# A change to a kernel

A Trainium2 kernel in raw Bass. Each change is traced through the code before it is run; then its result is given, and at the end why.

## The inputs

From the reference program:

~~~python
kernel_name = 'mk_cond_seq_d4_seqx_r4_c81b8e'
~~~

The reference program's inputs, by name, type and shape:

~~~text
x: float32 [4, 512, 288]
cond_1152: float32 [4, 288]
L0_cond_w_adaln: float32 [288, 1728]
L0_cond_b_adaln: float32 [1728]
L0_cond_w_qkv: float32 [288, 864]
L0_cond_b_qkv: float32 [864]
L0_cond_w_proj: float32 [288, 288]
L0_cond_b_proj: float32 [288]
L0_cond_w_gate: float32 [288, 4]
L0_cond_w1: float32 [4, 288, 1152]
L0_cond_b1: float32 [4, 1152]
L0_cond_w2: float32 [4, 1152, 288]
L0_cond_b2: float32 [4, 288]
L1_cond_P: float32 [288, 64]
L1_cond_W: float32 [2016, 288]
L1_cond_b: float32 [2016]
L2_cond_w_mod: float32 [288, 1728]
L2_cond_b_mod: float32 [1728]
L2_cond_w_qkv: float32 [288, 864]
L2_cond_b_qkv: float32 [864]
L2_cond_g_q: float32 [18]
L2_cond_g_k: float32 [18]
L2_cond_w_proj: float32 [288, 288]
L2_cond_b_proj: float32 [288]
L2_cond_w1: float32 [288, 1152]
L2_cond_b1: float32 [1152]
L2_cond_w2: float32 [1152, 288]
L2_cond_b2: float32 [288]
L3_cond_W_qkv: float32 [288, 864]
L3_cond_b_qkv: float32 [864]
L3_cond_W_proj: float32 [288, 288]
L3_cond_b_proj: float32 [288]
L3_cond_W_fc1: float32 [288, 1152]
L3_cond_b_fc1: float32 [1152]
L3_cond_W_fc2: float32 [1152, 288]
L3_cond_b_fc2: float32 [288]
L3_cond_W_ada: float32 [288, 1728]
L3_cond_b_ada: float32 [1728]
~~~

## The kernel

This version passes the check below. Parts that the changes do not touch are left out, as marked.

~~~python
from contextlib import ExitStack
import numpy as np
import concourse.bass as bass
from concourse import mybir
F32 = mybir.dt.float32
BF16 = mybir.dt.bfloat16
ALU = mybir.AluOpType
ACT = mybir.ActivationFunctionType
AX_X = mybir.AxisListType.X
P = 128
B, N, C = 4, 512, 288
TB = N // P
# ... lines 13 to 16 left out
NH, HD = 16, C // 16
G = 4
NG = NH // G
GW = G * HD
HP = 32
# ... lines 22 to 27 left out
KM = 6 * HD
KS = KM + 3
# ... lines 30 to 33 left out
RING = 3
OS = 6
AHEAD, LEAD = 20, 24
HIGH, MIDDLE, LOW = range(3)
# ... lines 38 to 45 left out
A_QT = A_KT + RING * G * N * 2
A_SPL = A_QT + RING * G * N * 2
# ... lines 48 to 51 left out
A_MT = A_RB + 2 * N * 4
# ... lines 53 to 64 left out
        self.sem, self.per = sem, per
    def at(self, turn, k):
        return turn * self.per + (k + CREDIT)
def tiles_until(beat):
    if beat < 0:
# ... lines 70 to 80 stand in the diff
    elif u + 1 < B:
        at += [(k, ("T1", u + 1, c)) for c, k in enumerate((3, 4, 6))]
        at += [(k, ("QK", u + 1, c)) for c, k in enumerate((12, 13, 18, 19, 31))]
# ... lines 84 to 90 stand in the diff
def job_order():
    order = []
    for l in range(len(LAYERS)):
        first = [("T1", 0, c) for c in range(NC3)]
        v0, qk0 = [("V", 0, t) for t in range(TB)], [("QK", 0, c) for c in range(5)]
        if l == 1:
            first += [(w, 0, t) for t in range(TB) for w in "qk"] + v0
            first += [("T1", 1, c) for c in range(NC3)] + qk0 + [(w, 1, t) for t in range(TB) for w in "qk"]
        else:
            first += qk0 + v0
        first += [("M", 0)]
        last = [("P", B - 1, t) for t in range(TB)] + [("T2", B - 1, c) for c in range(NC3)]
# ... lines 103 to 106 left out
JOB = {job: i for i, job in enumerate(job_order())}
def norm_order():
    order = []
    for l in range(len(LAYERS)):
        kinds = ([("T1", 2), ("T1", 3), ("T2", 0)] if l == 1 else [("T1", 2), ("T2", 0), ("T1", 3)])
# ... lines 112 to 121 stand in the diff
    up, lo = [], []
    b = 1
# ... lines 124 to 135 left out
    before = np.broadcast_to((e[None] < e[:, None]).astype(np.float32).reshape(1, E * E), (P, E * E))
# ... lines 137 to 139 left out
def build(nc, dram):
    ctx = ExitStack()
    with ctx:
        def sb(name, shape, dt=F32):
            return ctx.enter_context(nc.sbuf_tensor(name, shape, dt))
        def sem(name):
            return ctx.enter_context(nc.semaphore(name))
# ... lines 147 to 161 left out
        xhat = sb("xhat", [P, TB, C])
# ... lines 163 to 167 left out
        before = sb("before", [P, E * E])
# ... lines 169 to 175 left out
        meanvar = sb("meanvar", [P, TB, 2])
        var_eps = sb("var_eps", [P, 2, TB])
        rstd = sb("rstd", [P, TB])
# ... lines 179 to 194 left out
        def at(base, n, dt=F32, p=P):
            a = arena[0:p, base // 4:base // 4 + (n * (2 if dt == BF16 else 4) + 3) // 4]
            return a.bitcast(BF16) if dt == BF16 else a
# ... lines 198 to 200 left out
        qT = [at(A_QT + i * G * N * 2, G * N, BF16).rearrange("p (h n) -> p h n", h=G) for i in range(RING)]
# ... lines 202 to 209 left out
        mT = [at(A_MT + i * N * 2, N, BF16, p=3 * G) for i in range(2)]
# ... lines 211 to 272 left out
        parts_of = {w: [nc.dram_tensor(f"{w}_parts{i}", [C, 6, N], BF16, kind="Internal").ap() for i in range(2)] for w in "qk"}
        den = [nc.dram_tensor(f"inverse_sums{i}", [G, N], F32, kind="Internal").ap() for i in range(2)]
# ... lines 275 to 310 left out
        ln_rstd = signal("pool", "ln_rstd", 1)
        ln_xhat = signal("dve", "ln_normalised", TB)
        ln_T = signal("pe", "ln_transposed", NC3)
        x_mm = [sem(f"side_bank_filled_{i}") for i in range(2)]
        x_free = [sem(f"side_bank_read_{i}") for i in range(2)]
# ... lines 316 to 322 stand in the diff
        max_mm = sem("max_scores")
# ... lines 324 to 326 left out
        mT_done = sem("max_rows_copied")
        s_mrows = [sem(f"max_rows_loaded_{i}") for i in range(2)]
# ... lines 329 to 374 left out
        def after(eng, s, count):
            if count > 0:
                eng.wait_ge(s, count)
# ... lines 378 to 388 left out
        def _(sp):
# ... lines 390 to 409 left out
            def store_part(n, c, kind):
                k = 5 * n + c
                i = k % 2
                sp.wait_ge((hi_done, mid_done, lo_done)[kind], k + 1)
                part = (part_h, part_m, part_l)[kind][i]
# ... lines 415 to 428 stand in the diff
                        sp.wait_ge(s_heads[i % RING], 32 * (i // RING + 1))
            def load_heads(l, gl):
                n, g = divmod(NG * B * l + gl, NG)
# ... lines 432 to 444 stand in the diff
            def store_inverses(i):
                sp.wait_ge(recip, i + 1)
                sp.dma_start(den[i % 2].rearrange("h (b c) -> (h b) c", c=N // HP), rc[i % 2][:, :]).then_inc(s_rec[i % 2], 16)
            def spread_inverses(i):
                sp.wait_ge(s_rec[i % 2], 16 * (i // 2 + 1))
                after(sp, o_ready, i - 1)
                sp.dma_start(rb[i % 2], den[i % 2].unsqueeze(1).to_broadcast([G, HP, N])).then_inc(s_rb[i % 2], 16)
            def store_pair(n, c):
                for kind in (HIGH, MIDDLE, LOW):
                    for k in (c, c + 1):
                        store_part(n, k, kind)
            def attention(l):
                n0, i0 = B * l, NG * B * l
                sp.wait_ge(ones_set, l + 1)
                for i in range(RING):
                    sp.dma_start(kT[i][KM:KS, :, :], mT[0]).then_inc(s_ones, 16)
# ... lines 461 to 464 left out
                for kind in (HIGH, MIDDLE, LOW):
# ... lines 466 to 472 stand in the diff
                i = i0 + NG * B - 1
# ... lines 474 to 476 left out
            def unit_group(l, u, g, more, shift):
                gl = NG * u + g
# ... lines 479 to 484 stand in the diff
                    scratch_free(n)
                    store_pair(n, 0)
                if gl:
                    store_inverses(i - 1)
                    spread_inverses(i - 1)
# ... lines 490 to 507 stand in the diff
            sp.dma_start(before[:, :], dram["c_before"]).then_inc(s_const, 16)
# ... lines 509 to 553 left out
        def _(pool):
# ... lines 555 to 558 left out
            nc.gpsimd.memset(consts[:, TB:2 * TB], EPS)
# ... lines 560 to 577 stand in the diff
                nc.gpsimd.tensor_copy(silu_b, silu[:, :, :].rearrange("p c b -> p (c b)").unsqueeze(2).to_broadcast([CH, NC3 * B, P])).then_inc(s_silu_b, 1)
            def lower_parts(l, u, c):
                n = B * l + u
# ... lines 581 to 588 stand in the diff
                pool.wait_ge(s_rb[i % 2], 16 * (i // 2 + 1))
# ... lines 590 to 594 left out
            def square(l, u, t):
                wait_read(pool, l, "q", u, t)
                wait_read(pool, l, "k", u, t)
                after(pool, sq_read, TB * u + t)
                nc.gpsimd.tensor_tensor(squares, qk[:, t, :], qk[:, t, :], ALU.mult).then_inc(sq_done, 1)
            def scale_heads(u):
                pool.wait_ge(inv_done, u + 1)
                for t in range(TB):
                    heads = qk[:, t, :].rearrange("p (h c) -> p h c", c=HD)
                    nc.gpsimd.tensor_tensor(heads, heads, head_inv[:, t, :].unsqueeze(2).to_broadcast([P, 2 * NH, HD]),
                                            ALU.mult).then_inc(qk_ready, 1)
            def plain_unit(l, u):
                i0, more = NG * (B * l + u), u + 1 < B
                if u:
                    divide_sums(i0 - 1)
                if more:
                    for c in range(4):
                        lower_parts(l, u + 1, c)
                if u:
                    add_projected(l, u - 1, 0)
                divide_sums(i0)
                if u:
                    add_projected(l, u - 1, 1)
                if more:
                    lower_parts(l, u + 1, 4)
# ... lines 620 to 635 stand in the diff
                if u:
                    divide_sums(i0 - 1)
                if more:
                    for c in range(2, 5):
                        lower_parts(l, u + 1, c)
                if u:
                    add_projected(l, u - 1, 0)
                divide_sums(i0)
# ... lines 644 to 651 left out
                if u + 2 < B:
# ... lines 653 to 661 stand in the diff
                divide_sums(i0 + 2)
            def attention(l):
# ... lines 664 to 666 left out
                nc.gpsimd.memset(mT[0], 1.0).then_inc(ones_set, 1)
# ... lines 668 to 670 left out
                    nc.gpsimd.memset(v[:, :, HD + 1:HP], 0.0).then_inc(s_init, 1)
# ... lines 672 to 678 stand in the diff
                    for t in range(TB):
                        square(l, 1, t)
                    scale_heads(1)
# ... lines 682 to 688 stand in the diff
                    if l == 1:
                        normed_unit(l, u)
                    else:
                        plain_unit(l, u)
# ... lines 693 to 702 stand in the diff
            for j in range(D):
                pool.wait_ge(hh_mm.sem, hh_mm.at(j, 0))
                settle()
# ... lines 706 to 715 stand in the diff
        def _(act):
            grant_credit(act, "act")
            def modulated(l, kind, u, c):
                m = NORM[l, kind, u]
                bank = filled(act, l, kind, u, c)
                k = 0 if kind == "T1" else 2
                if kind == "T2":
                    dst = h2T[:, c, u * N:(u + 1) * N]
                else:
                    dst = hT[:, c, :]
                    if u or l:
                        filled(act, *((l, "V", u - 1, TB - 1) if u else (l - 1, "V", B - 1, TB - 1)))
                nc.scalar.activation(dst, bank, ACT.Identity, bias=modT[:, k, c, u:u + 1],
                                     scale=modT[:, k + 1, c, u:u + 1]).then_inc(bank_free(l, kind, u, c), 1)
            def rows_modulated(l, kind, u):
                for c in range(NC3):
                    modulated(l, kind, u, c)
            def high_part(l, u, c):
# ... lines 734 to 740 stand in the diff
                act.wait_ge(av_done, TB * (i + 1))
# ... lines 742 to 745 left out
            def copy_max_rows(l, gl):
                i = NG * B * l + gl
                bank = filled(act, l, "M", gl)
                after(act, s_mrows[i % 2], 16 * (i // 2))
                if gl < 2:
                    act.wait_ge(s_ones, 16 * RING * (l + 1))
# ... lines 752 to 757 stand in the diff
            def exponent(l, beat):
# ... lines 759 to 761 left out
                if beat % G == 0:
                    after(act, av_done, step - 1)
                j = beat % G
                nc.scalar.activation(pT[:, step % 2, j * N:(j + 1) * N], ps[:, k % 3, :], ACT.Exp, scale=SCALE).then_inc(exp_done, 1)
            def beside(l, beat):
                u, b = divmod(beat, 64)
                g, r = divmod(b, 16)
                gl = NG * u + g
# ... lines 770 to 784 stand in the diff
                    if more and b in (4, 5, 7):
# ... lines 786 to 793 stand in the diff
                elif l == 1:
                    act.wait_ge(rt_z.sem, rt_z.at(B, 0))
                act.wait_ge(s_attw[l], 80 if l == 1 else 64)
                after(act, f2_mm.sem, f2_mm.at(ITER0[l], 0))
                rows_modulated(l, "T1", 0)
                if l == 1:
                    deviation(0)
                    rows_modulated(l, "T1", 1)
                for c in range(5):
                    high_part(l, 0, c)
# ... lines 804 to 810 left out
                rows_modulated(l, "T2", B - 1)
            def mlp(l, e):
                b1 = experts[e % 2][3]
                act.wait_ge(s_mlpw[WSET[l] + e], 64)
                for b in range(B):
                    q = b + (ITER0[l] + B * e)
                    for k, m in enumerate(FC1_ORDER):
# ... lines 818 to 842 left out
        def _(dve):
# ... lines 844 to 847 left out
            def row_sums(m, u, t):
                v.bn_stats(stats[:, t, :], x[:, u * TB + t, :]).then_inc(ln_stats.sem, 1)
            def row_moments(m):
                dve.wait_ge(ln_xhat.sem, ln_xhat.at(m, 0))
                for t in range(TB):
                    dve.wait_ge(ln_stats.sem, ln_stats.at(m, t + 1))
                    settle()
                    v.bn_aggr(meanvar[:, t, :], stats[:, t, :]).then_inc(ln_mv.sem, 1)
            def moments(l, kind, u):
# ... lines 857 to 862 stand in the diff
                bank = filled(dve, l, "QK", u, c)
                dve.wait_ge(hi_done, k + 1)
                after(dve, lo_done, k - 1)
                v.scalar_tensor_tensor(out=rest[i][:, 0:w], in0=bank[:, 0:w], scalar=qk_col[:, c:c + 1], in1=part_h[i][:, 0:w],
                                       op0=ALU.mult if l == 1 else ALU.add,
                                       op1=ALU.subtract).then_inc(bank_free(l, "QK", u, c), 1)
            def keep_values(l, u, t):
                n = B * l + u
                bank = filled(dve, l, "V", u, t)
                if t == 0:
                    after(dve, av_done, NG * TB * (n - 1))
                    dve.wait_ge(s_init, 4 + 2 * l)
                dst = vals[n % 2][:, t, :].rearrange("p (h c) -> p h c", c=HP)[:, :, 0:HD]
                v.tensor_tensor(dst, bank[:, 0:C].rearrange("p (h c) -> p h c", c=HD),
# ... lines 877 to 883 left out
            def split_maxima(l, gl):
                i = NG * B * l + gl
                m, parts = mx[gl % 2], mp[i % 2][:, :].rearrange("p (t a j) -> p t a j", a=3, j=G)
# ... lines 887 to 889 left out
                after(dve, mT_done, i - 1)
                v.tensor_scalar(neg[0], rows, -1.0, None, ALU.mult).then_inc(m_step, 1)
                dve.wait_ge(m_step, 3 * i + 1)
                v.scalar_tensor_tensor(out=left, in0=rows, scalar=-1.0, in1=neg[0], op0=ALU.mult,
                                       op1=ALU.subtract).then_inc(m_step, 1)
# ... lines 895 to 897 left out
                v.tensor_tensor(neg[2], left, neg[1], ALU.subtract).then_inc(m_ready, 1)
            def invert_sums(i):
                dve.wait_ge(s_den[i % 2], 16 * (i // 2 + 1))
                after(dve, s_rec[i % 2], 16 * (i // 2))
# ... lines 902 to 905 left out
                v.tensor_tensor(tmp[:, t % 2, :], bank[:, 0:C], gates[:, u, 0, :], ALU.mult).then_inc(bank_free(l, "P", u, t), 1)
# ... lines 907 to 928 left out
            def variance(u):
                dve.wait_ge(sq_read, TB * (u + 1))
                after(dve, inv_done, u)
# ... lines 932 to 944 left out
            def center_weights():
# ... lines 946 to 952 left out
                for flat in (*(w_qkv[:, c, 0:2 * C] for c in range(NC3)), b_qk[:, :]):
                    heads = flat.rearrange("p (h c) -> p h c", c=HD)
                    step(v.tensor_reduce(sums_of, heads, AX_X, ALU.add))
                    step(v.scalar_tensor_tensor(out=heads, in0=sums_of.unsqueeze(2).to_broadcast([P, 2 * NH, HD]),
                                                scalar=-1.0 / HD, in1=heads, op0=ALU.mult, op1=ALU.add))
                assert count[0] == CENTER_STEPS, count
            def beside(l, beat):
                u, b = divmod(beat, 64)
                g, r = divmod(b, 16)
                gl = NG * u + g
                more, ahead = u + 1 < B, u + 2 < B
                if r == 9 and gl:
                    invert_sums(NG * B * l + gl - 1)
                if l == 1:
                    if more and b in (4, 5, 6, 7):
                        keep_values(l, u + 1, b - 4)
                    if ahead and b < TB:
# ... lines 970 to 977 stand in the diff
                        keep_qk(l, u + 2, (30, 35, 40, 46).index(b))
                    if u and b in (29, 36, 41, 45):
                        new_row_sums(l, u - 1, (29, 36, 41, 45).index(b))
                    if u and b == 47:
                        row_moments(NORM[l, "T2", u - 1])
                    if ahead and b in (34, 39, 44, 55):
                        sum_squares(u + 2, (34, 39, 44, 55).index(b))
                    if ahead and b == 56:
                        variance(u + 2)
                    if ahead and b == 58:
                        inverse_deviation(u + 2)
                else:
                    if more and b in (16, 17, 22, 23, 33):
                        remainder(l, u + 1, (16, 17, 22, 23, 33).index(b))
                    if more and b in (38, 39, 47, 48):
                        keep_values(l, u + 1, (38, 39, 47, 48).index(b))
                    if u and b in (25, 30, 35, 41):
                        gate_projected(l, u - 1, (25, 30, 35, 41).index(b))
                    if u and b in (28, 32, 37, 44):
# ... lines 997 to 1006 stand in the diff
                dve.wait_ge(s_attw[l], 80 if l == 1 else 64)
                if l == 1:
# ... lines 1009 to 1012 left out
                    sum_squares(0, TB - 1)
# ... lines 1014 to 1020 stand in the diff
                    for t in range(TB):
# ... lines 1022 to 1025 left out
                                split_maxima(l, 0)
                        sum_squares(1, t)
# ... lines 1028 to 1034 stand in the diff
                        keep_values(l, 0, t)
                    for k in range(AHEAD):
# ... lines 1037 to 1045 left out
                invert_sums(NG * B * (l + 1) - 1)
                for t in range(TB):
# ... lines 1048 to 1053 stand in the diff
                b2 = experts[e % 2][2]
                xt = x[:, b * TB + t, :]
# ... lines 1056 to 1065 left out
            def mods(l, k):
                if k == 0:
                    dve.wait_ge(s_modw[l], 48)
                    if l:
                        for c in range(NC3):
                            wait_read(dve, l - 1, "T2", B - 1, c)
# ... lines 1072 to 1074 left out
                    v.tensor_tensor(flat, psM[:, 0, 0:4 * NC3 * B].rearrange("p (k b) -> p k b", b=B),
                                    mod_bias[:, l, :].unsqueeze(2).to_broadcast([P, 4 * NC3, B]), ALU.add).then_inc(s_modstep, 1)
# ... lines 1077 to 1123 left out
            def householder(j):
# ... lines 1125 to 1131 left out
                def after(k):
                    dve.wait_ge(hh_step.sem, hh_step.at(j, k))
# ... lines 1134 to 1160 left out
            def qr_stage(k):
# ... lines 1162 to 1174 left out
                elif k == 2:
# ... lines 1176 to 1179 left out
                    step(v.tensor_copy(inv, e64.unsqueeze(1).to_broadcast([D, 2, D])))
                elif k < 15 and k % 2:
                    step(v.tensor_copy(prod, pair))
                elif k < 15:
                    step(v.tensor_tensor(inv, inv, pair, ALU.subtract))
# ... lines 1185 to 1197 left out
            def rotation():
# ... lines 1199 to 1204 left out
                step(v.tensor_tensor(half_e, ex.rearrange("p (i n) -> p i n", n=D)[:, B:2 * B, :],
                                     e64.unsqueeze(1).to_broadcast([D, B, D]), ALU.subtract))
# ... lines 1207 to 1209 left out
                for b in range(B):
# ... lines 1211 to 1214 left out
                        dve.wait_ge(rt_mm.sem, rt_mm.at(b, t + 1))
                        v.tensor_tensor(xt, psS[:, t, 0:C], xt, ALU.add).then_inc(rt_add.sem, 1)
# ... lines 1217 to 1222 stand in the diff
                count = [start]
                def step(ins):
# ... lines 1225 to 1227 left out
                if part == 0:
                    dve.wait_ge(s_skew_in, 16)
                    step(v.tensor_tensor(A[:, :, :], A[:, :, :], sign.unsqueeze(1).to_broadcast([D, B, D]), ALU.mult))
                    step(v.tensor_reduce(hs[:, 10:14], A[:, :, :], AX_X, ALU.add, apply_absolute_value=True))
                    step(v.tensor_reduce(hs[:, 14:15], hs[:, 10:14], AX_X, ALU.max))
                elif part == 1:
                    dve.wait_ge(s_norm_pe, 1)
                    step(v.tensor_reduce(junk[0:1, 0:1], psT[0:1, 0:D], AX_X, ALU.max))
                else:
# ... lines 1237 to 1247 left out
                    step(v.tensor_copy(ex.rearrange("p (i n) -> p i n", n=D), eye[0:D, 0:D].unsqueeze(1).to_broadcast([D, 2 * B, D])))
                    assert count[0] == NORM_STEPS, count
            def series_term(i):
                dve.wait_ge(ho_mm.sem, ho_mm.at(i, 1))
                v.scalar_tensor_tensor(out=ex.rearrange("p (i n) -> p i n", n=D), in0=psT[0:D, :].rearrange("p (i n) -> p i n", n=D),
                                       scalar=over_k[:, bass.ds(i, 1)], in1=eye[0:D, 0:D].unsqueeze(1).to_broadcast([D, 2 * B, D]),
                                       op0=ALU.mult, op1=ALU.add).then_inc(ho_dve.sem, 1)
            def squaring(i):
                dve.wait_ge(sq_dve.sem, sq_dve.at(i, 0))
                dve.wait_ge(sq_mm.sem, sq_mm.at(i, 1))
                v.tensor_tensor(ex_t, psT[0:D, :], ex, ALU.subtract).then_inc(sq_t.sem, 1)
# ... lines 1259 to 1266 left out
            dve.wait_ge(s_eye, 3)
            v.tensor_tensor(silu[:, :, :], cond[:, :, :], silu_t[:, :, :], ALU.mult).then_inc(s_silu, 1)
# ... lines 1269 to 1275 stand in the diff
                v.tensor_tensor(v_skew[:, i * 512:(i + 1) * 512], psS[0:B, i % 4, :], b_skew[:, i * 512:(i + 1) * 512],
                                ALU.add).then_inc(s_skew_v, 1)
# ... lines 1278 to 1314 left out
            for b in range(B):
# ... lines 1316 to 1322 stand in the diff
            dve.wait_ge(s_mlpw[WSET[2]], 64)
# ... lines 1324 to 1328 left out
        def _(pe):
# ... lines 1330 to 1333 left out
            def mods(l, k):
                if k == 0:
# ... lines 1336 to 1341 left out
                    for i, col in enumerate((0, 1, 3, 4)):
# ... lines 1343 to 1372 left out
            def rows_transposed(l, kind, u, c):
                m = NORM[l, kind, u]
                bank = open_bank(l, kind, u, c)
                pe.wait_ge(ln_xhat.sem, ln_xhat.at(m + 1, 0))
                for t in range(TB):
                    if c < 2:
                        last = nc.tensor.transpose(bank[:, t * P:(t + 1) * P], xhat[:, t, c * P:(c + 1) * P], eye[:, :])
                    else:
                        for r in range(0, P, RS):
                            last = mmul(bank[r:r + RS, t * P:(t + 1) * P], xhat[:, t, 2 * P:C], eye[:, :], start=True, stop=True)
                last.then_inc(bank_filled(l, kind, u, c), 1)
                if c == NC3 - 1:
                    pe.wait_ge(x_mm[JOB[l, kind, u, c] % 2], JOB[l, kind, u, c] // 2 + 1)
                    pe.sem_inc(ln_T.sem, NC3)
            def input_ready(l, u):
                for c in range(NC3):
                    wait_read(pe, l, "T1", u, c)
            def project_qk(l, u, c):
# ... lines 1391 to 1400 left out
                if c % 2:
                    for i in (c - 1, c):
                        w, f = CHUNKS[i]
                        col, r = f + (C if w == "k" else 0), RS * (i % 2)
                        mmul(side_bank(l, "QK", u, i), w_qkv[r:r + RS, 2, col:col + P], hT[r:r + RS, 2, :],
                             start=False, stop=True).then_inc(bank_filled(l, "QK", u, i), 1)
            def last_columns(l, u, bank):
# ... lines 1408 to 1414 left out
                last.then_inc(bank_filled(l, "QK", u, 4), 1)
# ... lines 1416 to 1434 left out
            def heads_transposed(l, u, c):
                bank = open_bank(l, "QK", u, c)
                if c == 0:
                    pe.wait_ge(qk_ready, TB * (u + 1))
                for t in range(TB):
                    if c < 4:
                        w, f = CHUNKS[c]
                        col = f + (C if w == "k" else 0)
                        last = nc.tensor.transpose(bank[:, t * P:(t + 1) * P], qk[:, t, col:col + P], eye[:, :])
                    else:
                        for j in range(2):
                            r, o, col = 2 * RS * (t // 2) + RS * j, P * (t % 2), 2 * P + C * j
                            last = mmul(bank[r:r + RS, o:o + P], qk[:, t, col:col + RS], eye[:, :], start=True, stop=True)
                last.then_inc(bank_filled(l, "QK", u, c), 1)
            def max_rows(l, gl):
                i = NG * B * l + gl
                bank = open_bank(l, "M", gl).bitcast(BF16)
                pe.wait_ge(m_ready, i + 1)
                for t in range(TB):
                    last = nc.tensor.transpose(bank[0:3 * G, t * P:(t + 1) * P], mp[i % 2][:, 3 * G * t:3 * G * (t + 1)], eye16[:, :])
                last.then_inc(bank_filled(l, "M", gl), 1)
            def max_scores(l, k):
# ... lines 1457 to 1459 left out
                if k % 16 == 0:
                    pe.wait_ge(s_heads[n % RING], 32 * (n // RING + 1))
# ... lines 1462 to 1464 left out
            def scores(l, beat):
                k = 256 * l + beat
                n, (kb, j) = k // 16, divmod(beat % 16, G)
                if beat % 16 == 0:
                    pe.wait_ge(s_mrows[n % 2], 16 * (n // 2 + 1))
                after(pe, exp_done, k - 2)
                mmul(ps[:, k % 3, :], kT[n % RING][0:KS, j, kb * P:(kb + 1) * P], qT[n % RING][0:KS, j, :],
                     start=True, stop=True).then_inc(s_mm, 1)
            def values(l, step):
# ... lines 1474 to 1476 left out
                if kb == 0:
                    after(pe, o_raw, n)
# ... lines 1479 to 1494 left out
            def gate_product(u):
                bank = open_bank(0, "GATE", u, 0)
                for c in range(NC3):
                    wait_read(pe, 0, "T2", u, c)
# ... lines 1499 to 1504 left out
            def beside(l, beat):
                u, b = divmod(beat, 64)
# ... lines 1507 to 1519 stand in the diff
                        project(l, u - 1, (24, 31, 36, 41).index(b))
                    if ahead and b in (28, 33, 38, 43):
# ... lines 1522 to 1529 stand in the diff
                    if more and b in (12, 13, 18, 19, 31):
                        project_qk(l, u + 1, (12, 13, 18, 19, 31).index(b))
                    if u and b in (23, 28, 33, 39):
# ... lines 1533 to 1540 stand in the diff
                pe.wait_ge(s_attw[l], 80 if l == 1 else 64)
                pe.wait_ge(s_mod, 9 * (l + 1))
                pe.wait_ge(s_ones, 16 * RING * (l + 1))
                if l == 1:
                    pe.wait_ge(s_center, CENTER_STEPS)
                for c in range(NC3):
                    rows_transposed(l, "T1", 0, c)
                if l == 1:
# ... lines 1549 to 1553 left out
                    for c in range(NC3):
                        rows_transposed(l, "T1", 1, c)
                    for c in range(5):
                        heads_transposed(l, 0, c)
# ... lines 1558 to 1569 left out
                max_rows(l, 0)
# ... lines 1571 to 1580 left out
                for c in range(NC3):
                    rows_transposed(l, "T2", B - 1, c)
                if l == 0:
                    gate_product(B - 1)
            def mlp(l, e):
                pe.wait_ge(s_mlpw[WSET[l] + e], 64)
                if e == 0:
                    for c in range(NC3):
                        wait_read(pe, l, "T2", B - 1, c)
# ... lines 1590 to 1840 left out
~~~

## The check

Each version is built for the chip and then run in the instruction-level simulator with its race detector on. The run must end, and the outputs must be finite and agree with the reference within bounds. A version can fail by a data race, a semaphore race, a deadlock, NaN or inf, wrong values, a read of memory that it has not written, or a refusal by the build. The simulator fills memory that was never written with NaN and refuses most reads of bytes that still belong to an earlier tile.

## Change 1, to the kernel above

~~~diff
--- before.py
+++ after.py
@@ -70,11 +70,11 @@
         return AHEAD
     return min(16 * TB * NG, AHEAD + 1 + beat + min((beat + 1) // 2, LEAD - AHEAD))
 def unit_jobs(l, u):
-    at = [(10 + 16 * g, ("M", 4 * u + g + 1)) for g in range(NG) if 4 * u + g + 1 < B * NG]
+    at = [(9 + 16 * g, ("M", 4 * u + g + 1)) for g in range(NG) if 4 * u + g + 1 < B * NG]
     if l == 1:
         if u + 1 < B:
             at += [(2 + t, ("V", u + 1, t)) for t in range(TB)]
-            at += [(k, ("QK", u + 1, c)) for c, k in enumerate((7, 8, 13, 14, 17))]
+            at += [(k, ("QK", u + 1, c)) for c, k in enumerate((6, 7, 13, 14, 17))]
         if u + 2 < B:
             at += [(20 + c, ("T1", u + 2, c)) for c in range(NC3)]
             at += [(28 + 5 * t + i, (w, u + 2, t)) for t in range(TB) for i, w in enumerate("qk")]
@@ -84,7 +84,7 @@
         at += [(k, ("V", u + 1, t)) for t, k in enumerate((36, 37, 45, 46))]
     if u:
         at += [(k, ("P", u - 1, t)) for t, k in enumerate((24, 31, 36, 41) if l == 1 else (23, 28, 33, 39))]
-        at += [(k, ("T2", u - 1, c)) for c, k in enumerate((53, 54, 55) if l == 1 else (51, 52, 53))]
+        at += [(k, ("T2", u - 1, c)) for c, k in enumerate((52, 53, 54) if l == 1 else (50, 51, 52))]
         if l == 0:
             at += [(56, ("GATE", u - 1, 0))]
     return [job for _, job in sorted(at, key=lambda a: a[0])]
@@ -112,10 +112,8 @@
         order += [(l, *k) for k in [("T1", 0), ("T1", 1), *kinds, ("T2", 1), ("T2", 2), ("T2", 3)]]
     return order
 NORM = {norm: m for m, norm in enumerate(norm_order())}
-def stored_parts(c):
-    return 16 * (12 if c % 5 == 4 else 3)
 def parts_stored(c):
-    return sum(stored_parts(k) for k in range(c % 2, c + 1, 2))
+    return sum(64 if k % 5 == 4 else 16 for k in range(c % 2, c + 1, 2))
 def host_constants():
     r = np.arange(D)
     eye = np.eye(P, dtype=np.float32)
@@ -316,7 +314,7 @@
         hi_done = sem("high_parts_ready")
         mid_done = sem("middle_parts_ready")
         lo_done = sem("low_parts_ready")
-        s_parts = [sem(f"parts_stored_{i}") for i in range(2)]
+        s_parts = [[sem(f"{kind}_parts_stored_{i}") for i in range(2)] for kind in ("high", "middle", "low")]
         s_heads = [sem(f"heads_loaded_{i}") for i in range(RING)]
         s_ones = sem("ones_rows_loaded")
         ones_set = sem("ones_set")
@@ -415,14 +413,14 @@
                 if c < 4:
                     w, f = CHUNKS[c]
                     dst = parts_of[w][n % 2][f:f + P, SLOTS[w][kind], :]
-                    sp.dma_start(dst, part.unsqueeze(1).to_broadcast([P, dst.shape[1], N])).then_inc(s_parts[i], 16)
+                    sp.dma_start(dst, part.unsqueeze(1).to_broadcast([P, dst.shape[1], N])).then_inc(s_parts[kind][i], 16)
                     return
                 for half in range(2):
                     for j, w in enumerate("qk"):
                         r = 2 * RS * half + RS * j
                         dst = parts_of[w][n % 2][2 * P:C, SLOTS[w][kind], half * (N // 2):(half + 1) * (N // 2)]
                         src = part[r:r + RS, 0:N // 2].unsqueeze(1).to_broadcast([RS, dst.shape[1], N // 2])
-                        sp.dma_start(dst, src).then_inc(s_parts[i], 16)
+                        sp.dma_start(dst, src).then_inc(s_parts[kind][i], 16)
             def scratch_free(n):
                 for i in range(4 * (n - 2), 4 * (n - 1)):
                     if i >= 0:
@@ -432,13 +430,11 @@
                 i = NG * n + g
                 after(sp, s_mm, 16 * (i - RING + 1))
                 for c in ((0, 1), (0, 1, 2, 3), (2, 3), (2, 3, 4))[g]:
-                    sp.wait_ge(s_parts[(5 * n + c) % 2], parts_stored(5 * n + c))
+                    for kind in (HIGH, MIDDLE, LOW):
+                        sp.wait_ge(s_parts[kind][(5 * n + c) % 2], parts_stored(5 * n + c))
                 for w, dst in (("k", kT), ("q", qT)):
                     src = parts_of[w][n % 2].rearrange("(h d) s n -> h (d s) n", d=HD)
                     sp.dma_start(dst[i % RING][0:KM, :, :], src[G * g:G * (g + 1)].rearrange("h r n -> r h n")).then_inc(s_heads[i % RING], 16)
-            def max_rows(i):
-                sp.wait_ge(mT_done, i + 1)
-                sp.dma_start(qT[i % RING][KM:KS, :, :], mT[i % 2]).then_inc(s_mrows[i % 2], 16)
             def move_sums(i):
                 sp.wait_ge(o_raw, i + 1)
                 sp.dma_start(dn[i % 2][:, :], oT[i % OS][HD:P:HP, :]).then_inc(s_den[i % 2], 16)
@@ -466,7 +462,6 @@
                     store_part(n0, 4, kind)
                 load_heads(l, 1)
                 load_heads(l, 2)
-                max_rows(i0)
                 for u in range(B):
                     for g in range(NG):
                         unit_group(l, u, g, u + 1 < B, 1 if l == 1 else 2)
@@ -479,6 +474,13 @@
                 i, n = NG * B * l + gl, B * l + u + 1
                 if gl and gl + 2 < NG * B:
                     load_heads(l, gl + 2)
+                if more and g == shift:
+                    if l == 1:
+                        for kind in (MIDDLE, LOW):
+                            for c in (2, 3):
+                                store_part(n, c, kind)
+                    for kind in (HIGH, MIDDLE, LOW):
+                        store_part(n, 4, kind)
                 if gl:
                     move_sums(i - 1)
                 if more and g == shift - 1:
@@ -490,18 +492,10 @@
                 if more and g == shift - 1:
                     for c in (2, 3):
                         store_part(n, c, HIGH)
-                if gl + 1 < NG * B:
-                    max_rows(i + 1)
-                if more and g == shift - 1:
+                if more and g == shift - 1 and l != 1:
                     for kind in (MIDDLE, LOW):
                         for c in (2, 3):
                             store_part(n, c, kind)
-                    if l == 1:
-                        for kind in (HIGH, MIDDLE, LOW):
-                            store_part(n, 4, kind)
-                if more and l != 1 and g == shift:
-                    for kind in (HIGH, MIDDLE, LOW):
-                        store_part(n, 4, kind)
             sp.dma_start(cond[:, :, :], dram["cond"]).then_inc(s_start, 16)
             sp.dma_start(mod_bias[:, :, :], dram["mod_bias"]).then_inc(s_start, 16)
             sp.dma_start(eye[:, :], dram["c_eye"]).then_inc(s_const, 16)
@@ -560,18 +554,13 @@
             nc.gpsimd.memset(half[:, :], 0.5)
             nc.gpsimd.memset(var_eps[:, 1, :], EPS).then_inc(s_init, 2)
             pool.wait_ge(s_init, 2)
-            def normalise(l, kind, u):
+            def root(l, kind, u):
                 m = NORM[l, kind, u]
                 pool.wait_ge(ln_mv.sem, ln_mv.at(m, TB))
                 nc.gpsimd.tensor_tensor(var_eps[:, 0, :], meanvar[:, :, 1], consts[:, TB:2 * TB], ALU.add).then_inc(ln_eps.sem, 1)
                 pool.wait_ge(ln_eps.sem, ln_eps.at(m, 1))
                 pool.wait_ge(ln_xhat.sem, ln_xhat.at(m, 0))
                 nc.gpsimd.tensor_tensor(rstd[:, :], var_eps[:, 0, :], consts[:, 0:TB], ALU.pow).then_inc(ln_rstd.sem, 1)
-                pool.wait_ge(ln_T.sem, ln_T.at(m, 0))
-                pool.wait_ge(ln_rstd.sem, ln_rstd.at(m, 1))
-                for t in range(TB):
-                    nc.gpsimd.tensor_scalar(xhat[:, t, :], x[:, u * TB + t, :], meanvar[:, t, 0:1], rstd[:, t:t + 1],
-                                            ALU.subtract, ALU.mult).then_inc(ln_xhat.sem, 1)
             def spread_silu(l):
                 if l:
                     pool.wait_ge(f2_mm.sem, f2_mm.at(ITER0[l], 0))
@@ -581,8 +570,9 @@
                 k = 5 * n + c
                 i, w = k % 2, N if c < 4 else N // 2
                 wait_read(pool, l, "QK", u, c)
-                after(pool, s_parts[i], parts_stored(k - 2) if k >= 2 else 0)
+                after(pool, s_parts[MIDDLE][i], parts_stored(k - 2) if k >= 2 else 0)
                 nc.gpsimd.tensor_copy(part_m[i][:, 0:w], rest[i][:, 0:w]).then_inc(mid_done, 1)
+                after(pool, s_parts[LOW][i], parts_stored(k - 2) if k >= 2 else 0)
                 pool.wait_ge(mid_done, k + 1)
                 nc.gpsimd.tensor_tensor(part_l[i][:, 0:w], rest[i][:, 0:w], part_m[i][:, 0:w], ALU.subtract).then_inc(lo_done, 1)
             def divide_sums(i):
@@ -620,16 +610,16 @@
                 if u:
                     add_projected(l, u - 1, 2)
                     add_projected(l, u - 1, 3)
+                if u:
+                    root(l, "T2", u - 1)
                 divide_sums(i0 + 1)
-                if u:
-                    normalise(l, "T2", u - 1)
+                if u + 2 < B:
+                    root(l, "T1", u + 2)
                 divide_sums(i0 + 2)
-                if u + 2 < B:
-                    normalise(l, "T1", u + 2)
             def normed_unit(l, u):
                 i0, more = NG * (B * l + u), u + 1 < B
                 if u + 2 < B:
-                    normalise(l, "T1", u + 2)
+                    root(l, "T1", u + 2)
                 if more:
                     lower_parts(l, u + 1, 0)
                     lower_parts(l, u + 1, 1)
@@ -653,9 +643,9 @@
                     square(l, u + 2, 2)
                 if u:
                     add_projected(l, u - 1, 3)
+                if u:
+                    root(l, "T2", u - 1)
                 divide_sums(i0 + 1)
-                if u:
-                    normalise(l, "T2", u - 1)
                 if u + 2 < B:
                     square(l, u + 2, 3)
                     scale_heads(u + 2)
@@ -672,7 +662,7 @@
                 if l == 1:
                     for t in range(TB):
                         square(l, 0, t)
-                    normalise(l, "T1", 1)
+                    root(l, "T1", 1)
                     scale_heads(0)
                     for c in range(5):
                         lower_parts(l, 0, c)
@@ -682,7 +672,7 @@
                 else:
                     lower_parts(l, 0, 0)
                     lower_parts(l, 0, 1)
-                    normalise(l, "T1", 1)
+                    root(l, "T1", 1)
                     for c in range(2, 5):
                         lower_parts(l, 0, c)
                 for u in range(B):
@@ -693,10 +683,10 @@
                 divide_sums(NG * B * (l + 1) - 1)
                 for t in range(TB):
                     add_projected(l, B - 1, t)
-                normalise(l, "T2", B - 1)
+                root(l, "T2", B - 1)
             pool.wait_ge(s_silu, 1)
             spread_silu(0)
-            normalise(0, "T1", 0)
+            root(0, "T1", 0)
             attention(0)
             pool.wait_ge(s_const, 32)
             pool.wait_ge(x1_ready, NT)
@@ -706,10 +696,10 @@
                 nc.gpsimd.tensor_copy(pick[:, :], eye[0:D, bass.ds(j, 1)].to_broadcast([D, P])).then_inc(hh_pick.sem, 1)
                 pool.wait_ge(hh_nrm2.sem, hh_nrm2.at(j, 1))
                 nc.gpsimd.tensor_tensor(hs[:, 2:3], hs[:, 1:2], half[:, :], ALU.pow).then_inc(hh_nrm.sem, 1)
-            normalise(1, "T1", 0)
+            root(1, "T1", 0)
             spread_silu(1)
             attention(1)
-            normalise(2, "T1", 0)
+            root(2, "T1", 0)
             spread_silu(2)
             attention(2)
         @block.scalar
@@ -734,7 +724,7 @@
                 k = 5 * (B * l + u) + c
                 i, w = k % 2, N if c < 4 else N // 2
                 bank = filled(act, l, "QK", u, c)
-                after(act, s_parts[i], parts_stored(k - 2) if k >= 2 else 0)
+                after(act, s_parts[HIGH][i], parts_stored(k - 2) if k >= 2 else 0)
                 by = {"scale" if l == 1 else "bias": qk_col[:, c:c + 1]}
                 nc.scalar.activation(part_h[i][:, 0:w], bank[:, 0:w], ACT.Identity, **by).then_inc(hi_done, 1)
             def keep_sums(i):
@@ -752,6 +742,7 @@
                 nc.scalar.activation(mT[i % 2], bank.bitcast(BF16)[0:3 * G, 0:N], ACT.Copy).then_inc(mT_done, 1)
                 act.wait_ge(mT_done, i + 1)
                 act.sem_inc(bank_free(l, "M", gl), 1)
+                nc.scalar.dma_start(qT[i % RING][KM:KS, :, :], mT[i % 2]).then_inc(s_mrows[i % 2], 16)
             def deviation(u):
                 act.wait_ge(var_done, u + 1)
                 nc.scalar.activation(head_inv[:, :, :], head_tmp[:, :, :], ACT.Sqrt).then_inc(root_done, 1)
@@ -770,15 +761,15 @@
                 more, ahead = u + 1 < B, u + 2 < B
                 if r == 3 and gl:
                     keep_sums(NG * B * l + gl - 1)
-                if r == 11 and gl + 1 < NG * B:
+                if r == 10 and gl + 1 < NG * B:
                     copy_max_rows(l, gl + 1)
                 if l == 1:
-                    if more and b in (8, 9, 14, 15, 18):
-                        high_part(l, u + 1, (8, 9, 14, 15, 18).index(b))
+                    if more and b in (7, 8, 14, 15, 18):
+                        high_part(l, u + 1, (7, 8, 14, 15, 18).index(b))
                     if ahead and b in (21, 22, 23):
                         modulated(l, "T1", u + 2, b - 21)
-                    if u and b in (54, 55, 56):
-                        modulated(l, "T2", u - 1, b - 54)
+                    if u and b in (53, 54, 55):
+                        modulated(l, "T2", u - 1, b - 53)
                     if ahead and b == 57:
                         deviation(u + 2)
                 else:
@@ -786,8 +777,8 @@
                         modulated(l, "T1", u + 1, (4, 5, 7).index(b))
                     if more and b in (15, 16, 21, 22, 32):
                         high_part(l, u + 1, (15, 16, 21, 22, 32).index(b))
-                    if u and b in (52, 53, 54):
-                        modulated(l, "T2", u - 1, b - 52)
+                    if u and b in (51, 52, 53):
+                        modulated(l, "T2", u - 1, b - 51)
             def attention(l):
                 if l == 0:
                     act.wait_ge(s_skew_out, 16)
@@ -857,6 +848,17 @@
                 for t in range(TB):
                     row_sums(NORM[l, kind, u], u, t)
                 row_moments(NORM[l, kind, u])
+            def normalise(l, kind, u, t):
+                m = NORM[l, kind, u]
+                if t == 0:
+                    dve.wait_ge(ln_T.sem, ln_T.at(m, 0))
+                    dve.wait_ge(ln_rstd.sem, ln_rstd.at(m, 1))
+                v.tensor_scalar(xhat[:, t, :], x[:, u * TB + t, :], meanvar[:, t, 0:1], rstd[:, t:t + 1],
+                                ALU.subtract, ALU.mult).then_inc(ln_xhat.sem, 1)
+            def normed_rows(l, u):
+                moments(l, "T1", u)
+                for t in range(TB):
+                    normalise(l, "T1", u, t)
             def remainder(l, u, c):
                 k = 5 * (B * l + u) + c
                 i, w = k % 2, N if c < 4 else N // 2
@@ -970,8 +972,14 @@
                         row_sums(NORM[l, "T1", u + 2], u + 2, b)
                     if ahead and b == 4:
                         row_moments(NORM[l, "T1", u + 2])
-                    if more and b in (9, 10, 15, 16, 19):
-                        remainder(l, u + 1, (9, 10, 15, 16, 19).index(b))
+                    if ahead and b in (6, 7):
+                        for t in (0, 1) if b == 6 else (2, 3):
+                            normalise(l, "T1", u + 2, t)
+                    if u and b in (49, 50):
+                        for t in (0, 1) if b == 49 else (2, 3):
+                            normalise(l, "T2", u - 1, t)
+                    if more and b in (8, 9, 15, 16, 19):
+                        remainder(l, u + 1, (8, 9, 15, 16, 19).index(b))
                     if u and b in (26, 33, 38, 42):
                         gate_projected(l, u - 1, (26, 33, 38, 42).index(b))
                     if ahead and b in (30, 35, 40, 46):
@@ -997,10 +1005,16 @@
                         new_row_sums(l, u - 1, (28, 32, 37, 44).index(b))
                     if u and b == 45:
                         row_moments(NORM[l, "T2", u - 1])
-                    if ahead and b in (55, 56, 58, 59):
-                        row_sums(NORM[l, "T1", u + 2], u + 2, (55, 56, 58, 59).index(b))
-                    if ahead and b == 60:
+                    if u and b in (47, 48):
+                        for t in (0, 1) if b == 47 else (2, 3):
+                            normalise(l, "T2", u - 1, t)
+                    if ahead and b in (52, 53, 54, 55):
+                        row_sums(NORM[l, "T1", u + 2], u + 2, b - 52)
+                    if ahead and b == 56:
                         row_moments(NORM[l, "T1", u + 2])
+                    if ahead and b in (58, 59):
+                        for t in (0, 1) if b == 58 else (2, 3):
+                            normalise(l, "T1", u + 2, t)
                     if l == 0 and u and b == 58:
                         keep_logits(u - 1)
             def attention(l):
@@ -1014,7 +1028,7 @@
                     variance(0)
                     for t in range(TB):
                         keep_values(l, 0, t)
-                    moments(l, "T1", 1)
+                    normed_rows(l, 1)
                     inverse_deviation(0)
                     for c in range(5):
                         remainder(l, 0, c)
@@ -1028,7 +1042,7 @@
                     variance(1)
                     inverse_deviation(1)
                 else:
-                    moments(l, "T1", 1)
+                    normed_rows(l, 1)
                     for c in range(5):
                         remainder(l, 0, c)
                     for t in range(TB):
@@ -1048,6 +1062,8 @@
                     gate_projected(l, B - 1, t)
                     new_row_sums(l, B - 1, t)
                 row_moments(NORM[l, "T2", B - 1])
+                for t in range(TB):
+                    normalise(l, "T2", B - 1, t)
                 if l == 0:
                     keep_logits(B - 1)
             def mlp_out(l, q, b, e, t):
@@ -1217,6 +1233,9 @@
                     if b == 1:
                         dve.wait_ge(rt_add.sem, rt_add.at(1, 0))
                         moments(1, "T1", 0)
+                    if b == 2:
+                        for t in range(TB):
+                            normalise(1, "T1", 0, t)
                 dve.wait_ge(rt_add.sem, rt_add.at(B, 0))
             def skew_norm(part):
                 start = (0, 3, 4)[part]
@@ -1269,7 +1288,7 @@
             for k in range(9):
                 mods(0, k)
             dve.wait_ge(s_x, 16)
-            moments(0, "T1", 0)
+            normed_rows(0, 0)
             dve.wait_ge(s_skew_b, 16)
             for i in range(8):
                 dve.wait_ge(s_skew_mm, i + 1)
@@ -1316,7 +1335,7 @@
                 for t in range(TB):
                     mlp_out(1, b + ITER0[1], b, 0, t)
             dve.wait_ge(x2_ready.sem, x2_ready.at(ITER0[2], 0))
-            moments(2, "T1", 0)
+            normed_rows(2, 0)
             for k in range(9):
                 mods(2, k)
             attention(2)
@@ -1507,13 +1526,13 @@
                 g, r = divmod(b, 16)
                 gl = NG * u + g
                 more, ahead = u + 1 < B, u + 2 < B
-                if r == 10 and gl + 1 < NG * B:
+                if r == 9 and gl + 1 < NG * B:
                     max_rows(l, gl + 1)
                 if l == 1:
                     if more and b in (2, 3, 4, 5):
                         project_values(l, u + 1, b - 2)
-                    if more and b in (7, 8, 13, 14, 17):
-                        heads_transposed(l, u + 1, (7, 8, 13, 14, 17).index(b))
+                    if more and b in (6, 7, 13, 14, 17):
+                        heads_transposed(l, u + 1, (6, 7, 13, 14, 17).index(b))
                     if ahead and b in (20, 21, 22):
                         rows_transposed(l, "T1", u + 2, b - 20)
                     if u and b in (24, 31, 36, 41):
@@ -1522,8 +1541,8 @@
                         project_q(l, u + 2, (28, 33, 38, 43).index(b))
                     if ahead and b in (29, 34, 39, 44):
                         project_k(l, u + 2, (29, 34, 39, 44).index(b))
-                    if u and b in (53, 54, 55):
-                        rows_transposed(l, "T2", u - 1, b - 53)
+                    if u and b in (52, 53, 54):
+                        rows_transposed(l, "T2", u - 1, b - 52)
                 else:
                     if more and b in (3, 4, 6):
                         rows_transposed(l, "T1", u + 1, (3, 4, 6).index(b))
@@ -1533,8 +1552,8 @@
                         project(l, u - 1, (23, 28, 33, 39).index(b))
                     if more and b in (36, 37, 45, 46):
                         project_values(l, u + 1, (36, 37, 45, 46).index(b))
-                    if u and b in (51, 52, 53):
-                        rows_transposed(l, "T2", u - 1, b - 51)
+                    if u and b in (50, 51, 52):
+                        rows_transposed(l, "T2", u - 1, b - 50)
                     if l == 0 and u and b == 56:
                         gate_product(u - 1)
             def attention(l):
~~~

### Trace

1. The diff in order, without judgement.
- `unit_jobs`: M jobs move 10→9, layer 1 QK to 6,7, T2 one beat earlier.
- `stored_parts` is removed, and `parts_stored` now counts one kind (16 or 64).
- `s_parts` becomes 3×2 semaphores, and the stores, `load_heads`, `high_part` and `lower_parts` use `s_parts[kind][i]`.
- The SP `max_rows` is removed, and ACT issues the `mT`→`qT[KM:KS]` DMA inside `copy_max_rows`.
- `unit_group`: stores of c=4 (and layer 1 middle/low of 2,3) move ahead of `move_sums`.
- Pool `normalise` becomes `root` (only `var_eps`, `rstd`); DVE gains `normalise` and `normed_rows`, which write `xhat` and increment `ln_xhat`.
- Pool reorders `root` against `divide_sums`. ACT, DVE and PE beats shift to match.
- DVE calls `normed_rows` at (0,0), at (l,1) in both branches, and at (2,0). Layer 1 unit 0 is normalised inside `rotation` at b == 2, and T2 of unit B-1 after its `row_moments`.

2. Counts of `parts_stored`. For c<4 one DMA per kind gives 16. For c=4 there are two halves times two tensors, four DMAs, 64 per kind. The old value was 16·3 and 16·12 over all kinds, a third of which is 16 and 64. For k=6 the sum covers 0,2,4,6 = 16+16+64+16 = 112, which matches four stores of that parity. The counts agree.

3. Does `high_part(k)` now overwrite `part_h[i]` while `remainder(k-2)` still reads it? The old wait included the low store of k-2, and the new one only the high store. The remaining route is the side bank: `remainder` carries `.then_inc(bank_free(l, "QK", u, c), 1)`, and the two side banks alternate by `JOB` parity. A QK job k is at least two jobs after k-2, so its bank can be opened only after `remainder(k-2)` freed one. The bodies of `filled` and `open_bank` are left out. On the printed parity scheme the overwrite is ordered.

4. Does the middle copy of k overwrite `part_m[i]` while the low subtraction of k-2 reads it? `lower_parts` first does `wait_read(pool, l, "QK", u, c)`, which follows `remainder(k)`, and that has `after(dve, lo_done, k - 1)`. So the low of k-2 has finished. `part_l` has its own wait on `s_parts[LOW][i]`.

5. Max rows from ACT. SP formerly had `after(sp, s_mm, 16 * (i - RING + 1))` in front of the write to `qT[i % RING]`. On ACT, group i is copied after `filled(act, l, "M", gl)`. PE issues that transpose during group i-1, after every score matmul of group i-3. The Trainium skill's TensorE page states that matmuls complete in program order, so the readers of the slot are done. The source is guarded by `act.wait_ge(mT_done, i + 1)`, and the semaphore is not shared by two DMAs in flight because of `after(act, s_mrows[i % 2], 16 * (i // 2))`. Rows 108 to 110 do not meet the head load's rows 0 to 107.

6. SP order. With shift 2, group 1 stores parts 0 to 3, group 2 loads the next unit's group 0 (parts 0,1), then stores 4. The pool reaches `lower_parts(l, u + 1, 4)` after `divide_sums(i0)`, whose inverses SP spread in group 1. With shift 1, c=4 has its remainder at beat 19 and its pool step ahead of `divide_sums(i0)`. Neither waits on a later SP line.

7. Steady-state normalisation. Layer 1: `row_moments` at beat 4, pool `root` at the head of `normed_unit`, DVE `normalise` at 6 and 7. T2: moments at 47, normalise at 49, with `root` ahead of `divide_sums(i0 + 1)`. Layers 0 and 2: T2 moments 45, normalise 47; T1 moments 56, normalise 58, with `root` after `divide_sums(i0 + 1)`, whose inversion DVE does at beat 41. All these meet in order. `rstd` and `meanvar` are protected by `ln_xhat.at(m, 0)` in `root` and in `row_moments`.

8. The start of a layer must be run separately, because DVE now waits for the pool where it did not before. Layer 0, DVE, else branch:
`normed_rows(l, 1)`
`for c in range(5): remainder(l, 0, c)`.
`normed_rows` does `moments`, then `normalise(l, "T1", 1, 0)`, which waits `ln_rstd.at(m, 1)`. For (0,"T1",1), m = 1, so this is two `root` increments above the credit. Only `root(0, "T1", 0)` has been done, giving one. The second comes from `root(0, "T1", 1)`.

9. Where is that on the pool? Layer 0 branch:
`lower_parts(l, 0, 0)`
`lower_parts(l, 0, 1)`
`root(l, "T1", 1)`.
The first of these starts with `wait_read(pool, l, "QK", u, c)` for QK unit 0, c=0. It reads `rest[0]`, written for this part only by `remainder(0, 0, 0)`, whose `then_inc(bank_free(l, "QK", u, c), 1)` is the read being waited for. That remainder is in the DVE stream after `normed_rows`. DVE therefore waits for pool's `root`, and the pool waits for DVE's remainder.

10. Could anything break the cycle? The credit is included in `at`, so it does not supply the missing increment. `wait_read`'s body is left out, yet k=0 has no earlier remainder that could satisfy it. No other printed line increments `ln_rstd`. In the old code DVE did only `moments(l, "T1", 1)` there and went straight on to the remainders, while the pool normalised after its two lower parts; the cycle is new. Each engine executes its stream in order, so neither can pass its wait.

11. Is layer 1 affected? There the pool runs `root(l, "T1", 1)` before `scale_heads(0)` and all `lower_parts`. DVE's `inverse_deviation(0)` follows `normed_rows`, which needs from the pool only that root. Its start is free of the cycle. For layer 1 unit 0, `rotation` normalises at b == 2 after moments at b == 1, and the pool is past the householder loop, so that wait is met. Layer 2 has the same cycle as layer 0.

12. Weighing. The buffer reuse in steps 3 to 5 is ordered through bank turns and matmul order. The cycle in steps 8 and 9 is independent of timing and is met at the start of layer 0's attention, before any output is formed. The forecast is a hang: DVE at `ln_rstd`, the pool at the QK read of unit 0, with PE, ACT and SP stalling behind them.

Verdict before the run: it deadlocks (chance of passing: 3 in 100).

### Result

The version deadlocked.

~~~text
DeadlockException: Deadlock detected!
simulate(): machine quiescent with 49 timeline(s) still parked — deadlock:
  core 0 I-12023: parked on SemWait { wait: SyncWait { sync_type: semaphore, id: 152, ant_name: Some("side_bank_read_1"), wait_mode: sem_ge_imm, wait_value: Some(2), wait_reg: None }, receive_overhead_ns: 29 }
  core 0 I-1563: parked on SemWait { wait: SyncWait { sync_type: semaphore, id: 152, ant_name: Some("side_bank_read_1"), wait_mode: sem_ge_imm, wait_value: Some(2), wait_reg: None }, receive_overhead_ns: 35 }
[cut]
~~~

## Trying a fix

Steps 8 and 9 found it. By `job_order`, QK chunk 0 is job 3, hence `side_bank_read_1` at least 2, which the pool awaits; I-12023 and I-1563 both park there. The cut message names no engines. The pool must run `root(l, "T1", 1)` before any `lower_parts`.

~~~diff
--- before.py
+++ after.py
@@ -671,8 +671,6 @@
                     scale_heads(1)
                 else:
-                    lower_parts(l, 0, 0)
-                    lower_parts(l, 0, 1)
                     root(l, "T1", 1)
-                    for c in range(2, 5):
+                    for c in range(5):
                         lower_parts(l, 0, c)
                 for u in range(B):
~~~

The root now waits only for the DVE moments of unit 1, which precede every remainder, so `normed_rows(l, 1)` can finish and the remainders release the lower parts. Layers 0 and 2 share this branch; layer 1 already has this order. No semaphore count or buffer changes. The risk is a second fault hidden behind the early hang, such as the ACT row load or the split part semaphores; their printed waits appear ordered. Chance of passing: 80 in 100.

The patched version passed the check.

The pass confirms that the cycle is gone and shows no second fault behind it in the simulator; the patched version was not run on a chip. The patch cures the fault, giving up the first two lower parts ahead of the root. "must run" is too strong: moving DVE's `normalise` calls behind its remainders would also break the cycle. "waits only for the DVE moments" omits `ln_eps` and `ln_xhat`.

## Why change 1 failed

The deciding rule comes from the code: each engine's stream is in order, and a wait whose increment lies behind it in a cycle is never met. Before the change DVE ran only `moments(l, "T1", 1)` there, and the pool normalised itself. A chip would hang too (not run); the Trainium skill's page on hangs lists unsatisfiable semaphore waits as a cause.

The trace in hindsight. The forecast was right. Steps 8 and 9 decided it. Step 3 rests on the left-out bodies of `filled` and `open_bank`. The pass of the patched version, which differs from the failing one only in the pool order, supports steps 3 to 7 in the simulator and agrees with step 11's finding that layer 1 is free of the cycle. Layer 2's cycle, named in step 11, was not reached in the failing run; the repair removes it as well.

To carry over. When work moves from one engine to another and the receiving engine gains a wait, run the prologue of each layer as well as the steady loop: check that what the new wait needs is not issued behind a wait for something later in the waiting engine's own stream.
